# A change to a kernel

A Trainium2 kernel in Tile. Each change is traced through the code before it is run; then its result is given, and at the end why.

## The inputs

From the reference program:

~~~python
kernel_name = 'mk_sandwich_d1_jaxref_r8_fc04b2'
~~~

The reference program's inputs, by name, type and shape:

~~~text
L0_attn_hidden_states: float32 [4, 512, 256]
L0_attn_in_proj_w: float32 [1024, 256]
L0_attn_conv_w: float32 [512, 4]
L0_attn_conv_b: float32 [512]
L0_attn_x_proj_w: float32 [48, 512]
L0_attn_dt_proj_w: float32 [512, 16]
L0_attn_dt_proj_b: float32 [512]
L0_attn_A: float32 [512, 16]
L0_attn_D: float32 [512]
L0_attn_out_proj_w: float32 [256, 512]
L0_ffn_w_router: float32 [256, 16]
L0_ffn_we1: float32 [16, 256, 128]
L0_ffn_we3: float32 [16, 256, 128]
L0_ffn_we2: float32 [16, 128, 256]
L0_ffn_ws1: float32 [256, 512]
L0_ffn_ws3: float32 [256, 512]
L0_ffn_ws2: float32 [512, 256]
~~~

## The kernel

This version passes the check below. Lines that stand in the diff are not repeated here, as marked.

~~~python
from contextlib import ExitStack
import concourse.bass as bass
import concourse.tile as tile
from concourse import mybir
from concourse.bass import ts
from concourse.masks import make_identity
from concourse._compat import with_exitstack
F32 = mybir.dt.float32
AF = mybir.ActivationFunctionType
# ... lines 10 to 15 stand in the diff
R = 16
KC = 4
# ... lines 18 to 322 stand in the diff
    from concourse.bass_utils import run_bass_kernel_spmd
    v = {k: np.asarray(x) for k, x in inputs.items()}
    m, f = "L0_attn_", "L0_ffn_"
# ... lines 326 to 347 stand in the diff
        k: nc.dram_tensor(f"in_{k}", x.shape, mybir.dt.from_np(x.dtype), kind="ExternalInput").ap()
        for k, x in arrays.items()
    }
    out = nc.dram_tensor("out_x", (B, L, D), F32, kind="ExternalOutput").ap()
    with tile.TileContext(nc) as tc:
        mamba_then_moe(tc, aps, out)
    r = run_bass_kernel_spmd(nc, [{f"in_{k}": x for k, x in arrays.items()}], core_ids=[0])
    return r.results[0]["out_x"]
~~~

## The check

Each version is built for the chip and then run in the instruction-level simulator with its race detector on. The run must end, and the outputs must be finite and agree with the reference within bounds. A version can fail by a data race, a semaphore race, a deadlock, NaN or inf, wrong values, a read of memory that it has not written, or a refusal by the build. The simulator fills memory that was never written with NaN and refuses most reads of bytes that still belong to an earlier tile. Tile gives a tile its slot at its first write; tiles of one tag take their slots in the order in which the code first writes them, while other ready work may be reordered; a deadlock over slots is found when the kernel is built.

## Change 1, to the kernel above

~~~diff
--- before.py
+++ after.py
@@ -10,6 +10,7 @@
 ALU = mybir.AluOpType
 AX = mybir.AxisListType
 P = 128
+HP = P // 2
 B, L, D = 4, 512, 256
 DI = 512
 NS = 16
@@ -18,305 +19,526 @@
 E, H, HS = 16, 128, 512
 TOPK = 4
 EPS = 1e-5
-NI = L // P
-NT = B * NI
 CD = D // P
 CI = DI // P
-CH = HS // P
+U = 256
+NU = U // P
+UB = L // U
+N = B * UB
 SG = 2
 NG = NS // SG
+SB = 4
+CH = HS // H
+EX = CH + E
+EB = 4
+NB = EX // EB
+MS = R + 1 + 2 * NS
+SLOTS = CI * NG
 @with_exitstack
 def mamba_then_moe(ctx: ExitStack, tc: tile.TileContext, a: dict, out: bass.AP):
     nc = tc.nc
     V, S, G, T = nc.vector, nc.scalar, nc.gpsimd, nc.tensor
     PSUM = bass.MemoryType.PSUM
+    ctx.enter_context(tc.manual_schedule())
     const = ctx.enter_context(tc.tile_pool(name="const", bufs=1))
-    stat = ctx.enter_context(tc.tile_pool(name="stat", bufs=4))
-    x_all = const.tile([P, NT, D], F32, name="x_all")
-    x_in = a["x"].rearrange("b (i p) d -> p (b i) d", p=P)
-    out_v = out.rearrange("b (i p) d -> p (b i) d", p=P)
-    nc.sync.dma_start(out=x_all[:, 0:NI, :], in_=x_in[:, 0:NI, :])
+    stat = ctx.enter_context(tc.tile_pool(name="stat", bufs=6))
+    work = ctx.enter_context(tc.tile_pool(name="work", bufs=1))
+    dram = ctx.enter_context(tc.tile_pool(name="dram", bufs=3, space=bass.MemoryType.DRAM))
+    ps_e = ctx.enter_context(tc.tile_pool(name="ps_e", bufs=2, space=PSUM))
+    ps_y = ctx.enter_context(tc.tile_pool(name="ps_y", bufs=1, space=PSUM))
+    ps_o = ctx.enter_context(tc.tile_pool(name="ps_o", bufs=1, space=PSUM))
+    ps_h = ctx.enter_context(tc.tile_pool(name="ps_h", bufs=2, space=PSUM))
+    ps_g = ctx.enter_context(tc.tile_pool(name="ps_g", bufs=1, space=PSUM))
+    x_in = a["x"].rearrange("b (h i p) d -> p (b h) i d", p=P, i=NU)
+    out_v = out.rearrange("b (h i p) d -> p (b h) i d", p=P, i=NU)
+    xs = {}
+    def load_x(n):
+        xs[n] = work.tile([P, NU, D], F32, name="x", bufs=5)
+        nc.sync.dma_start(out=xs[n], in_=x_in[:, n])
+    load_x(0)
+    w_in = const.tile([P, CD, 2 * DI], F32, name="w_in")
+    w_in_v = a["w_in"].rearrange("(k p) e -> p k e", p=P)
+    nc.scalar.dma_start(out=w_in[:, :, 0:DI], in_=w_in_v[:, :, 0:DI])
+    chan = const.tile([P, CI, KC + 2 + NS], F32, name="chan")
+    nc.sync.dma_start(out=chan, in_=a["chan"].rearrange("(c p) k -> p c k", p=P))
+    w_x = const.tile([P, CI, MS], F32, name="w_x")
+    nc.sync.dma_start(out=w_x, in_=a["w_x"].rearrange("(c p) k -> p c k", p=P))
+    w_dt = const.tile([R + 1, DI], F32, name="w_dt")
+    nc.sync.dma_start(out=w_dt, in_=a["w_dt"])
+    one_row = const.tile([MS, 1], F32, name="one_row")
+    nc.sync.dma_start(out=one_row, in_=a["one_row"])
+    nc.scalar.dma_start(out=w_in[:, :, DI:], in_=w_in_v[:, :, DI:])
+    load_x(1)
+    w_out = const.tile([P, CI, D], F32, name="w_out")
+    nc.sync.dma_start(out=w_out, in_=a["w_out"].rearrange("(c p) d -> p c d", p=P))
+    w_r = const.tile([P, CD, E], F32, name="w_r")
+    nc.sync.dma_start(out=w_r, in_=a["w_router"].rearrange("(k p) e -> p k e", p=P))
     ident = const.tile([P, P], F32, name="ident")
     make_identity(nc, ident)
-    mhalf = const.tile([P, NI], F32, name="mhalf")
+    mhalf = const.tile([P, NU], F32, name="mhalf")
     G.memset(mhalf, -0.5)
-    def layer_norm_stats(srcs):
-        n = len(srcs)
-        mv = stat.tile([P, NI, 2], F32, name="mv")
+    fold = const.tile([P, HP], F32, name="fold")
+    G.tensor_tensor(fold, ident[:, 0:HP], ident[:, HP:P], ALU.add)
+    before_e = const.tile([P, E, E], F32, name="before_e")
+    G.memset(before_e, 1.0)
+    G.affine_select(
+        out=before_e, in_=before_e, compare_op=ALU.is_gt, fill=0.0, base=0,
+        pattern=[[1, E], [-1, E]], channel_multiplier=0,
+    )
+    carry = const.tile([P, CI, NG, SG], F32, name="carry")
+    tap = [[chan[:, c, k : k + 1] for k in range(KC)] for c in range(CI)]
+    conv_b = [chan[:, c, KC : KC + 1] for c in range(CI)]
+    d_skip = [chan[:, c, KC + 1 : KC + 2] for c in range(CI)]
+    a_state = [[chan[:, c, KC + 2 + s : KC + 3 + s] for s in range(NS)] for c in range(CI)]
+    def stats_of(srcs):
+        mv = stat.tile([P, NU, 2], F32, name="mv")
         for i, s in enumerate(srcs):
             st = stat.tile([P, 6], F32, name="st")
             V.bn_stats(st, s)
             V.bn_aggr(mv[:, i, :], st)
-        rstd = stat.tile([P, NI], F32, name="rstd")
-        var = mv[:, 0:n, 1:2].rearrange("p i o -> p (i o)")
-        G.tensor_scalar(rstd[:, 0:n], var, EPS, None, ALU.add)
-        G.tensor_tensor(rstd[:, 0:n], rstd[:, 0:n], mhalf[:, 0:n], ALU.pow)
-        return [(mv[:, i, 0:1], rstd[:, i : i + 1]) for i in range(n)]
-    def normalize(dst, src, mr):
-        V.tensor_scalar(dst, src, mr[0], mr[1], ALU.subtract, ALU.mult)
-    with ExitStack() as ph1:
-        wp = ph1.enter_context(tc.tile_pool(name="w1", bufs=1))
-        work = ph1.enter_context(tc.tile_pool(name="work", bufs=1))
-        dram = ph1.enter_context(tc.tile_pool(name="dram", bufs=2, space=bass.MemoryType.DRAM))
-        ps_a = ph1.enter_context(tc.tile_pool(name="ps_a", bufs=2, space=PSUM))
-        ps_y = ph1.enter_context(tc.tile_pool(name="ps_y", bufs=2, space=PSUM))
-        ps_g = ph1.enter_context(tc.tile_pool(name="ps_g", bufs=2, space=PSUM))
-        w_in = wp.tile([P, CD, 2 * DI], F32, name="w_in")
-        nc.scalar.dma_start(out=w_in, in_=a["w_in"].rearrange("(k p) e -> p k e", p=P))
-        chan = wp.tile([P, CI, KC + 3 + NS], F32, name="chan")
-        nc.sync.dma_start(out=chan, in_=a["chan"].rearrange("(c p) k -> p c k", p=P))
-        w_x = wp.tile([P, CI, R + 2 * NS], F32, name="w_x")
-        nc.sync.dma_start(out=w_x, in_=a["w_x"].rearrange("(c p) k -> p c k", p=P))
-        w_dt = wp.tile([R, DI], F32, name="w_dt")
-        nc.sync.dma_start(out=w_dt, in_=a["w_dt"])
-        w_out = wp.tile([P, CI, D], F32, name="w_out")
-        nc.sync.dma_start(out=w_out, in_=a["w_out"].rearrange("(c p) d -> p c d", p=P))
-        for b in range(1, B):
-            nc.sync.dma_start(out=x_all[:, ts(b, NI), :], in_=x_in[:, ts(b, NI), :])
-        conv_b = [chan[:, c, KC : KC + 1] for c in range(CI)]
-        dt_b = [chan[:, c, KC + 1 : KC + 2] for c in range(CI)]
-        d_skip = [chan[:, c, KC + 2 : KC + 3] for c in range(CI)]
-        a_state = [[chan[:, c, KC + 3 + s : KC + 4 + s] for s in range(NS)] for c in range(CI)]
-        taps = wp.tile([P, CI, KC, P], F32, name="taps")
-        for c in range(CI):
-            for k in range(KC):
-                V.tensor_scalar_mul(taps[:, c, k, :], ident, chan[:, c, k : k + 1])
-        live = {}
-        def before_scan(b):
-            tiles = [x_all[:, b * NI + i, :] for i in range(NI)]
-            mr = layer_norm_stats(tiles)
-            xn = work.tile([P, NI, D], F32, name="xn")
-            for i in range(NI):
-                normalize(xn[:, i, :], tiles[i], mr[i])
-            yield
-            xn_t = work.tile([P, CD, L], F32, name="xn_t")
+        return mv
+    def rstd_of(mv):
+        rstd = stat.tile([P, NU], F32, name="rstd")
+        G.tensor_scalar(rstd, mv[:, :, 1:2].rearrange("p i o -> p (i o)"), EPS, None, ALU.add)
+        G.tensor_tensor(rstd, rstd, mhalf, ALU.pow)
+        return rstd
+    def normalize(dst, srcs, mv, rstd):
+        for i, s in enumerate(srcs):
+            V.tensor_scalar(
+                dst[:, i, :], s, mv[:, i, 0:1], rstd[:, i : i + 1], ALU.subtract, ALU.mult
+            )
+    def tiles_of(t):
+        return [t[:, i, :] for i in range(NU)]
+    waiting = []
+    def silu_now():
+        for f in waiting:
+            f()
+        waiting.clear()
+    live = {}
+    pads = {}
+    bank = {"held": False}
+    def take(shape):
+        assert not bank["held"]
+        bank["held"] = True
+        return ps_g.tile(shape, F32, name="ps")
+    def free():
+        bank["held"] = False
+    def before(n):
+        steps = []
+        step = steps.append
+        q = {}
+        u = live[n] = {"xt": [], "gate": [], "dt": [], "u": [], "bt": [], "ct": []}
+        def stats():
+            q["mv"] = stats_of(tiles_of(xs[n]))
+            q["rstd"] = rstd_of(q["mv"])
+        def norm():
+            q["xn"] = work.tile([P, NU, D], F32, name="xn")
+            normalize(q["xn"], tiles_of(xs[n]), q["mv"], q["rstd"])
+        def transpose():
+            ps = q["ps"] = take([P, CD, U])
             for k in range(CD):
-                ps = ps_g.tile([P, L], F32, name="ps")
-                for i in range(NI):
-                    T.transpose(ps[:, ts(i, P)], xn[:, i, ts(k, P)], ident)
-                S.copy(xn_t[:, k, :], ps)
-                yield
-            def in_proj(m):
-                ps = ps_g.tile([P, L], F32, name="ps")
+                for i in range(NU):
+                    T.transpose(ps[:, k, ts(i, P)], q["xn"][:, i, ts(k, P)], ident)
+        def evict():
+            q["xn_t"] = work.tile([P, CD, U], F32, name="xn_t")
+            S.copy(q["xn_t"], q["ps"])
+            free()
+        step(stats), step(norm), step(transpose), step(evict)
+        def in_proj(m2):
+            def f():
+                ps = q["ps"] = take([P, 2, U])
+                for j in range(2):
+                    for k in range(CD):
+                        T.matmul(
+                            ps[:, j, :], w_in[:, k, ts(2 * m2 + j, P)], q["xn_t"][:, k, :],
+                            start=k == 0, stop=k == CD - 1,
+                        )
+            return f
+        def pad(m2):
+            def f():
+                xp = work.tile([P, 2, KC - 1 + U], F32, name="xp", bufs=4)
+                if n % UB:
+                    G.tensor_copy(xp[:, :, 0 : KC - 1], pads[m2][:, :, U:])
+                else:
+                    G.memset(xp[:, :, 0 : KC - 1], 0.0)
+                S.copy(xp[:, :, KC - 1 :], q["ps"])
+                pads[m2] = xp
+            return f
+        def conv(m2, j):
+            def f():
+                c, xp, acc = 2 * m2 + j, pads[m2], q["ps"][:, j, :]
+                if j == 0:
+                    q["xc"] = work.tile([P, 2, U], F32, name="xc", bufs=2)
+                V.tensor_scalar(acc, xp[:, j, KC - 1 :], tap[c][KC - 1], conv_b[c], ALU.mult, ALU.add)
+                for k in range(KC - 1):
+                    V.scalar_tensor_tensor(
+                        q["xc"][:, j, :] if k == KC - 2 else acc,
+                        xp[:, j, k : k + U], tap[c][k], acc, ALU.mult, ALU.add,
+                    )
+                if j == 1:
+                    xc = q["xc"]
+                    xt = work.tile([P, 2, U], F32, name="xt", bufs=4)
+                    u["xt"].append(xt)
+                    waiting.append(lambda: S.activation(xt, xc, AF.Silu))
+                    free()
+            return f
+        def gate(m2):
+            def f():
+                raw = work.tile([P, 2, U], F32, name="raw", bufs=2)
+                S.copy(raw, q["ps"])
+                free()
+                t = work.tile([P, 2, U], F32, name="gate", bufs=4)
+                u["gate"].append(t)
+                waiting.append(lambda: S.activation(t, raw, AF.Silu))
+            return f
+        for m2 in range(2):
+            step(in_proj(m2)), step(pad(m2)), step(conv(m2, 0)), step(conv(m2, 1))
+        for m2 in range(2):
+            step(in_proj(2 + m2)), step(gate(m2))
+        if n == 0:
+            step(silu_now)
+        silu_at = len(steps)
+        def x_proj():
+            assert not waiting
+            ps = q["ps"] = take([P, U])
+            for c in range(CI):
+                T.matmul(
+                    ps[0:MS, :], w_x[:, c, :], u["xt"][c // 2][:, c % 2, :], start=c == 0, stop=c == CI - 1
+                )
+        def ssm():
+            t = q["ssm"] = work.tile([MS, U], F32, name="ssm", bufs=2)
+            S.activation(t, q["ps"][0:MS, :], AF.Identity, bias=one_row)
+            free()
+            bc = q["bc"] = dram.tile([2 * NS, U], F32, name="bc")
+            nc.sync.dma_start(out=bc, in_=t[R + 1 :, :])
+        def dt_proj(m2):
+            def f():
+                ps = q["ps"] = take([P, 2, U])
+                for j in range(2):
+                    T.matmul(
+                        ps[:, j, :], w_dt[:, ts(2 * m2 + j, P)], q["ssm"][0 : R + 1, :], start=True, stop=True
+                    )
+            return f
+        def dt_raw():
+            q["raw"] = work.tile([P, 2, U], F32, name="raw", bufs=2)
+            S.copy(q["raw"], q["ps"])
+            free()
+        def softplus():
+            for src in (q["raw"], q["ps"]):
+                t = work.tile([P, 2, U], F32, name="dt", bufs=4)
+                S.activation(t, src, AF.Softplus)
+                u["dt"].append(t)
+            free()
+        def inputs():
+            for m2 in range(2):
+                t = work.tile([P, 2, U], F32, name="u", bufs=4)
+                G.tensor_tensor(t, u["dt"][m2], u["xt"][m2], ALU.mult)
+                u["u"].append(t)
+        def broadcast(g):
+            def f():
+                for lst, nm, r0 in ((u["bt"], "bt", 0), (u["ct"], "ct", NS)):
+                    t = work.tile([P, SB, U], F32, name=nm, bufs=NS // SB + 1)
+                    nc.sync.dma_start(
+                        out=t, in_=q["bc"][r0 + g * SB : r0 + (g + 1) * SB, :].partition_broadcast(P)
+                    )
+                    lst.append(t)
+            return f
+        step(x_proj), step(ssm), step(dt_proj(0)), step(dt_raw), step(dt_proj(1)), step(broadcast(0))
+        step(softplus), step(inputs)
+        for g in range(1, NS // SB):
+            step(broadcast(g))
+        return steps, silu_at
+    ys = {}
+    def fold_y(n, c):
+        def f():
+            t = ys.pop("sum")
+            y = ys["y"] = take([P, U])
+            for i in range(2):
+                T.matmul(y[i * HP : (i + 1) * HP, :], fold, t[:, i, :], start=True, stop=True)
+        return f
+    def close_y(n, c):
+        def f():
+            u = live[n]
+            xt, gate = u["xt"][c // 2][:, c % 2, :], u["gate"][c // 2][:, c % 2, :]
+            V.scalar_tensor_tensor(xt, xt, d_skip[c], ys.pop("y"), ALU.mult, ALU.add)
+            free()
+            G.tensor_tensor(gate, gate, xt, ALU.mult)
+        return f
+    expo, dbxs = {}, {}
+    def exps(k):
+        n, c, g = k // SLOTS, k // NG % CI, k % NG
+        if n == N:
+            return
+        h = expo[k] = ps_e.tile([P, SG, U], F32, name="h")
+        for j in range(SG):
+            S.activation(
+                h[:, j, :], live[n]["dt"][c // 2][:, c % 2, :], AF.Exp, scale=a_state[c][g * SG + j]
+            )
+    def inputs_of(k):
+        n, c, g = k // SLOTS, k // NG % CI, k % NG
+        if n == N:
+            return
+        t = dbxs[k] = work.tile([P, SG, U], F32, name="dbx", bufs=3)
+        ub = live[n]["u"][c // 2][:, c % 2, :].unsqueeze(1).to_broadcast([P, SG, U])
+        bt = live[n]["bt"][g * SG // SB][:, g * SG % SB : g * SG % SB + SG, :]
+        G.tensor_tensor(t, ub, bt, ALU.mult)
+    def scan(k):
+        n, c, g = k // SLOTS, k // NG % CI, k % NG
+        inputs_of(k + 2)
+        h, dbx = expo.pop(k), dbxs.pop(k)
+        for j in range(SG):
+            V.tensor_tensor_scan(
+                h[:, j, :], h[:, j, :], dbx[:, j, :], carry[:, c, g, j : j + 1] if n % UB else 0.0,
+                ALU.mult, ALU.add,
+            )
+        hc = work.tile([P, SG, U], F32, name="hc", bufs=3)
+        V.tensor_tensor(
+            hc, h, live[n]["ct"][g * SG // SB][:, g * SG % SB : g * SG % SB + SG, :], ALU.mult
+        )
+        if g == 0:
+            ys["q"] = ps_y.tile([P, 2, L], F32, name="yq")
+        yq = ys["q"]
+        for j in range(SG):
+            for i in range(2):
+                half = slice(i * HP, (i + 1) * HP)
+                T.matmul(
+                    yq[j * HP : (j + 1) * HP, i, 0:U], ident[half, half], hc[half, j, :],
+                    start=g == 0, stop=g == NG - 1,
+                )
+        if n % UB == 0:
+            S.copy(carry[:, c, g, :], h[:, :, U - 1])
+        exps(k + 2)
+        if g == NG - 1:
+            t = ys["sum"] = work.tile([P, 2, U], F32, name="ysum", bufs=2)
+            S.copy(t, yq[:, :, 0:U])
+    weights = {}
+    def load_w(m):
+        if m == N * NB:
+            return
+        t = weights[m] = work.tile([P, EB, 3 * D], F32, name="we", bufs=2)
+        nc.sync.dma_start(out=t, in_=a["we"][m % NB])
+    def after(n):
+        steps = []
+        step = steps.append
+        q = {}
+        def out_proj(i):
+            def f():
+                if i == 0:
+                    q["ps"] = take([P, NU, D])
+                for c in range(CI):
+                    T.matmul(
+                        q["ps"][:, i, :], live[n]["gate"][c // 2][:, c % 2, ts(i, P)], w_out[:, c, :],
+                        start=c == 0, stop=c == CI - 1,
+                    )
+            return f
+        def stats1():
+            q["mv"] = stats_of(tiles_of(q["ps"]))
+            q["rstd"] = rstd_of(q["mv"])
+        def norm1():
+            o = work.tile([P, NU, D], F32, name="xn")
+            normalize(o, tiles_of(q["ps"]), q["mv"], q["rstd"])
+            free()
+            G.tensor_tensor(xs[n], xs[n], o, ALU.add)
+        def stats2():
+            q["mv"] = stats_of(tiles_of(xs[n]))
+            q["rstd"] = rstd_of(q["mv"])
+        def norm2():
+            q["xn"] = work.tile([P, NU, D], F32, name="xn")
+            normalize(q["xn"], tiles_of(xs[n]), q["mv"], q["rstd"])
+        def transpose():
+            ps = q["ps"] = take([P, CD, U])
+            for k in range(CD):
+                for i in range(NU):
+                    T.transpose(ps[:, k, ts(i, P)], q["xn"][:, i, ts(k, P)], ident)
+        def evict():
+            q["xn_t"] = work.tile([P, CD, U], F32, name="xn_t2", bufs=2)
+            S.copy(q["xn_t"], q["ps"])
+            free()
+        def router():
+            ps = q["ps"] = take([P, NU, E])
+            for i in range(NU):
                 for k in range(CD):
-                    T.matmul(ps, w_in[:, k, ts(m, P)], xn_t[:, k, :], start=k == 0, stop=k == CD - 1)
-                return ps
-            xt, gate, dt = [], [], []
-            pads = {}
-            def conv_in(c):
-                xp = work.tile([P, KC - 1 + L], F32, name="xp", bufs=2)
-                G.memset(xp[:, 0 : KC - 1], 0.0)
-                S.copy(xp[:, KC - 1 :], in_proj(c))
-                pads[c] = xp
-            def conv(c):
-                xp = pads.pop(c)
-                ps = ps_g.tile([P, L], F32, name="ps")
-                for k in range(KC):
-                    T.matmul(ps, taps[:, c, k, :], xp[:, k : k + L], start=k == 0, stop=k == KC - 1)
-                t = work.tile([P, L], F32, name="xt", bufs=6)
-                S.activation(t, ps, AF.Silu, bias=conv_b[c])
-                xt.append(t)
-            conv_in(0)
-            yield
-            for c in range(CI):
-                if c + 1 < CI:
-                    conv_in(c + 1)
-                conv(c)
-                yield
-            ps = ps_g.tile([P, L], F32, name="ps")
-            for c in range(CI):
-                T.matmul(ps[0 : R + 2 * NS, :], w_x[:, c, :], xt[c], start=c == 0, stop=c == CI - 1)
-            ssm = work.tile([R + 2 * NS, L], F32, name="ssm", bufs=2)
-            V.tensor_copy(ssm, ps[0 : R + 2 * NS, :])
-            bc = dram.tile([2 * NS, L], F32, name="bc")
-            nc.sync.dma_start(out=bc, in_=ssm[R:, :])
-            yield
-            for c in range(CI):
-                t = work.tile([P, L], F32, name="gate", bufs=8)
-                S.activation(t, in_proj(CI + c), AF.Silu)
-                gate.append(t)
-                yield
-            bt, ct = [], []
-            for g in range(NG):
-                for what, lst, r0 in (("bt", bt, 0), ("ct", ct, NS)):
-                    t = work.tile([P, SG, L], F32, name=what, bufs=NG + 1)
-                    nc.sync.dma_start(out=t, in_=bc[r0 + g * SG : r0 + (g + 1) * SG, :].partition_broadcast(P))
-                    lst.append(t)
-            for c in range(CI):
-                ps = ps_g.tile([P, L], F32, name="ps")
-                T.matmul(ps, w_dt[:, ts(c, P)], ssm[0:R, :], start=True, stop=True)
-                t = work.tile([P, L], F32, name="dt", bufs=6)
-                S.activation(t, ps, AF.Softplus, bias=dt_b[c])
-                dt.append(t)
-                if c % 2:
-                    yield
-            live[b] = (xt, gate, dt, bt, ct)
-        def scan(b, c, steps):
-            xt, gate, dt, bt, ct = live[b]
-            u = work.tile([P, L], F32, name="u", bufs=2)
-            G.tensor_tensor(u, dt[c], xt[c], ALU.mult)
-            ub = u.unsqueeze(1).to_broadcast([P, SG, L])
-            y = ps_y.tile([P, L], F32, name="y")
-            for g in range(NG):
-                h = ps_a.tile([P, SG, L], F32, name="h")
-                for j in range(SG):
-                    S.activation(h[:, j, :], dt[c], AF.Exp, scale=a_state[c][g * SG + j])
-                dbx = work.tile([P, SG, L], F32, name="dbx", bufs=2)
-                G.tensor_tensor(dbx, ub, bt[g], ALU.mult)
-                for j in range(SG):
-                    V.tensor_tensor_scan(h[:, j, :], h[:, j, :], dbx[:, j, :], 0.0, ALU.mult, ALU.add)
-                hc = work.tile([P, SG, L], F32, name="hc", bufs=2)
-                V.tensor_tensor(hc, h, ct[g], ALU.mult)
-                for j in range(SG):
                     T.matmul(
-                        y, ident, hc[:, j, :], start=g == 0 and j == 0, stop=g == NG - 1 and j == SG - 1
+                        ps[:, i, :], q["xn_t"][:, k, ts(i, P)], w_r[:, k, :], start=k == 0, stop=k == CD - 1
                     )
-                next(steps, None)
-            V.scalar_tensor_tensor(xt[c], xt[c], d_skip[c], y, ALU.mult, ALU.add)
-            G.tensor_tensor(gate[c], gate[c], xt[c], ALU.mult)
-        def after_scan(b):
-            gate = live.pop(b)[1]
-            for half in range(NI // 2):
-                ps = ps_g.tile([P, 2, D], F32, name="ps")
-                for i in range(2):
-                    for c in range(CI):
+        def row(t):
+            return t.unsqueeze(2).to_broadcast([P, NU, E])
+        def logits():
+            lg = q["lg"] = stat.tile([P, NU, E], F32, name="lg")
+            red = q["red"] = stat.tile([P, NU], F32, name="red")
+            V.tensor_copy(lg, q["ps"])
+            free()
+            V.tensor_reduce(red, lg, AX.X, ALU.max)
+            V.tensor_tensor(lg, lg, row(red), ALU.subtract)
+            S.activation(lg, lg, AF.Exp)
+        def rank():
+            lg = q["lg"]
+            p_j = lg.unsqueeze(2).to_broadcast([P, NU, E, E])
+            p_e = lg.unsqueeze(3).to_broadcast([P, NU, E, E])
+            gt = work.tile([P, NU, E, E], F32, name="gt")
+            V.tensor_tensor(gt, p_j, p_e, ALU.is_gt)
+            eq = work.tile([P, NU, E, E], F32, name="eq")
+            V.tensor_tensor(eq, p_j, p_e, ALU.is_equal)
+            V.tensor_tensor(eq, eq, before_e.unsqueeze(1).to_broadcast([P, NU, E, E]), ALU.mult)
+            V.tensor_tensor(gt, gt, eq, ALU.add)
+            q["gt"] = gt
+        def choose():
+            lg, red = q["lg"], q["red"]
+            rk = stat.tile([P, NU, E], F32, name="rk")
+            V.tensor_reduce(rk, q["gt"], AX.X, ALU.add)
+            V.scalar_tensor_tensor(lg, rk, TOPK - 0.5, lg, ALU.is_lt, ALU.mult)
+            V.tensor_reduce(red, lg, AX.X, ALU.add)
+            V.reciprocal(red, red)
+            V.tensor_scalar_mul(red, red, TOPK / (TOPK + 1))
+            V.tensor_tensor(lg, lg, row(red), ALU.mult)
+        def turn():
+            ps = q["ps"] = take([P, U])
+            for i in range(NU):
+                T.transpose(ps[0:E, ts(i, P)], q["lg"][:, i, :], ident)
+        def weigh():
+            t = work.tile([E, U], F32, name="cw_t")
+            S.copy(t, q["ps"][0:E, :])
+            free()
+            cw = dram.tile([E, U], F32, name="cw")
+            nc.sync.dma_start(out=cw, in_=t)
+            q["cw"] = []
+            for m in range(E // EB):
+                t = work.tile([P, EB, U], F32, name="cwb", bufs=3)
+                nc.sync.dma_start(out=t, in_=cw[m * EB : (m + 1) * EB, :].partition_broadcast(P))
+                q["cw"].append(t)
+        chain = [stats2, norm2, transpose, evict, router, logits, rank, choose, turn, weigh]
+        step(out_proj(0)), step(out_proj(1)), step(stats1), step(norm1)
+        for f in chain[:4]:
+            step(f)
+        def hidden(m, w, j2):
+            def f():
+                if m == 0 and w == 0 and j2 == 0:
+                    q["h"] = {}
+                ps = q["h"][w, j2] = ps_h.tile([P, 2, U], F32, name="hid")
+                for j in range(2):
+                    for k in range(CD):
                         T.matmul(
-                            ps[:, i, :], gate[c][:, ts(2 * half + i, P)], w_out[:, c, :],
-                            start=c == 0, stop=c == CI - 1,
+                            ps[:, j, :], weights[n * NB + m][:, 2 * j2 + j, ts(2 * w + k, P)],
+                            q["xn_t"][:, k, :], start=k == 0, stop=k == CD - 1,
                         )
-                mr = layer_norm_stats([ps[:, i, :] for i in range(2)])
-                for i in range(2):
-                    t = b * NI + 2 * half + i
-                    o = work.tile([P, D], F32, name="o", bufs=2)
-                    normalize(o, ps[:, i, :], mr[i])
-                    G.tensor_tensor(x_all[:, t, :], x_all[:, t, :], o, ALU.add)
-                yield
-        def chain(*gens):
-            for g in gens:
-                yield from g
-        for _ in before_scan(0):
-            pass
-        for b in range(B):
-            steps = chain(
-                *([after_scan(b - 1)] if b > 0 else []), *([before_scan(b + 1)] if b + 1 < B else [])
+            return f
+        def silus(m):
+            def f():
+                q["s"] = []
+                for j2 in range(2):
+                    s = work.tile([P, 2, U], F32, name="s", bufs=3)
+                    S.activation(s, q["h"][0, j2], AF.Silu)
+                    q["s"].append(s)
+                silu_now()
+            return f
+        def product(m, j2):
+            def f():
+                g = work.tile([P, 2, U], F32, name="g", bufs=5)
+                if m == 0:
+                    V.scalar_tensor_tensor(
+                        g, q["h"][1, j2], 1.0 / (TOPK + 1), q["s"][j2], ALU.mult, ALU.mult
+                    )
+                else:
+                    V.tensor_tensor(g, q["h"][1, j2], q["s"][j2], ALU.mult)
+                    G.tensor_tensor(g, g, q["cw"][m - 1][:, 2 * j2 : 2 * j2 + 2, :], ALU.mult)
+                q["g", m, j2] = g
+            return f
+        def down(m, j2):
+            def f():
+                if m == 0 and j2 == 0:
+                    q["o"] = ps_o.tile([P, NU, D], F32, name="po")
+                g = q.pop(("g", m, j2))
+                for j in range(2):
+                    e = EB * m + 2 * j2 + j
+                    for i in range(NU):
+                        T.matmul(
+                            q["o"][:, i, :], g[:, j, ts(i, P)], weights[n * NB + m][:, 2 * j2 + j, 2 * D :],
+                            start=e == 0 and i == 0, stop=e == EX - 1, skip_group_check=True,
+                        )
+                if j2 == 1:
+                    load_w(n * NB + m + 2)
+            return f
+        rest = iter(chain[4:])
+        def also():
+            f = next(rest, None)
+            if f:
+                step(f)
+        for m in range(NB):
+            step(hidden(m, 0, 0))
+            if m:
+                step(down(m - 1, 0))
+            else:
+                also()
+            step(hidden(m, 0, 1))
+            if m == 0:
+                also()
+            step(silus(m))
+            if m:
+                step(down(m - 1, 1))
+            else:
+                also()
+            step(hidden(m, 1, 0))
+            if m == 0:
+                also()
+            step(product(m, 0))
+            step(hidden(m, 1, 1))
+            if m == 0:
+                also()
+            step(product(m, 1))
+            if m == 0:
+                also()
+        step(down(NB - 1, 0)), step(down(NB - 1, 1))
+        def finish():
+            q["mv"] = stats_of(tiles_of(q["o"]))
+            q["rstd"] = rstd_of(q["mv"])
+        def store():
+            o = work.tile([P, NU, D], F32, name="res", bufs=2)
+            normalize(o, tiles_of(q["o"]), q["mv"], q["rstd"])
+            G.tensor_tensor(o, o, xs[n], ALU.add)
+            nc.sync.dma_start(out=out_v[:, n], in_=o)
+        step(finish), step(store)
+        return steps
+    def spread(steps, first, last):
+        return [(first + i * (last - first) // len(steps), f) for i, f in enumerate(steps)]
+    load_w(0), load_w(1)
+    for f in before(0)[0]:
+        f()
+    for k in range(2):
+        exps(k), inputs_of(k)
+    for n in range(N):
+        folds = []
+        for c in range(CI - 1):
+            folds += [((c + 1) * NG, fold_y(n, c)), ((c + 1) * NG + 1, close_y(n, c))]
+        streams = [folds]
+        if n > 0:
+            streams.append(
+                [(0, fold_y(n - 1, CI - 1)), (1, close_y(n - 1, CI - 1))] + spread(after(n - 1), 2, SLOTS)
             )
-            for c in range(CI):
-                scan(b, c, steps if c > 0 else iter(()))
-            for _ in steps:
-                pass
-        for _ in after_scan(B - 1):
-            pass
-    wp = ctx.enter_context(tc.tile_pool(name="w2", bufs=1))
-    work = ctx.enter_context(tc.tile_pool(name="work2", bufs=2))
-    ps_h = ctx.enter_context(tc.tile_pool(name="ps_h", bufs=2, space=PSUM))
-    ps_o = ctx.enter_context(tc.tile_pool(name="ps_o", bufs=2, space=PSUM))
-    w_r = wp.tile([P, CD, E], F32, name="w_r")
-    nc.sync.dma_start(out=w_r, in_=a["w_router"].rearrange("(k p) e -> p k e", p=P))
-    ws1 = wp.tile([P, CD, HS], F32, name="ws1")
-    nc.sync.dma_start(out=ws1, in_=a["ws1"].rearrange("(k p) h -> p k h", p=P))
-    ws3 = wp.tile([P, CD, HS], F32, name="ws3")
-    nc.sync.dma_start(out=ws3, in_=a["ws3"].rearrange("(k p) h -> p k h", p=P))
-    ws2 = wp.tile([P, CH, D], F32, name="ws2")
-    nc.sync.dma_start(out=ws2, in_=a["ws2"].rearrange("(c p) d -> p c d", p=P))
-    we1, we3, we2 = [], [], []
-    for e0 in range(0, E, 2):
-        t1 = wp.tile([P, 2, CD, H], F32, name=f"we1_{e0}")
-        nc.sync.dma_start(out=t1, in_=a["we1"][e0 : e0 + 2].rearrange("e (k p) h -> p (e k) h", p=P))
-        t3 = wp.tile([P, 2, CD, H], F32, name=f"we3_{e0}")
-        nc.sync.dma_start(out=t3, in_=a["we3"][e0 : e0 + 2].rearrange("e (k p) h -> p (e k) h", p=P))
-        t2 = wp.tile([P, 2, D], F32, name=f"we2_{e0}")
-        nc.sync.dma_start(out=t2, in_=a["we2"][e0 : e0 + 2].rearrange("e p d -> p e d"))
-        for j in range(2):
-            we1.append(t1[:, j])
-            we3.append(t3[:, j])
-            we2.append(t2[:, j])
-    before = wp.tile([P, E, E], F32, name="before")
-    G.memset(before, 1.0)
-    G.affine_select(
-        out=before, in_=before, compare_op=ALU.is_gt, fill=0.0, base=0,
-        pattern=[[1, E], [-1, E]], channel_multiplier=0,
-    )
-    xn_t = wp.tile([P, CD, B * L], F32, name="xn_t2")
-    logits = wp.tile([P, NT, E], F32, name="logits")
-    cw = wp.tile([P, NT, E], F32, name="cw")
-    for b in range(B):
-        tiles = [x_all[:, b * NI + i, :] for i in range(NI)]
-        mr = layer_norm_stats(tiles)
-        xn = work.tile([P, NI, D], F32, name="xn2")
-        for i in range(NI):
-            normalize(xn[:, i, :], tiles[i], mr[i])
-        for k in range(CD):
-            ps = ps_h.tile([P, L], F32, name="h1")
-            for i in range(NI):
-                T.transpose(ps[:, ts(i, P)], xn[:, i, ts(k, P)], ident)
-            S.copy(xn_t[:, k, ts(b, L)], ps)
-        ps = ps_h.tile([P, NI, E], F32, name="h3")
-        for i in range(NI):
-            for k in range(CD):
-                T.matmul(
-                    ps[:, i, :], xn_t[:, k, ts(b * NI + i, P)], w_r[:, k, :], start=k == 0, stop=k == CD - 1
-                )
-        V.tensor_copy(logits[:, ts(b, NI), :], ps)
-    def row(t):
-        return t.unsqueeze(2).to_broadcast([P, NT, E])
-    red = wp.tile([P, NT], F32, name="red")
-    V.tensor_reduce(red, logits, AX.X, ALU.max)
-    V.tensor_tensor(logits, logits, row(red), ALU.subtract)
-    S.activation(logits, logits, AF.Exp)
-    V.tensor_reduce(red, logits, AX.X, ALU.add)
-    V.reciprocal(red, red)
-    V.tensor_tensor(logits, logits, row(red), ALU.mult)
-    rank = wp.tile([P, NT, E], F32, name="rank")
-    for b in range(B):
-        p = logits[:, ts(b, NI), :]
-        p_j = p.unsqueeze(2).to_broadcast([P, NI, E, E])
-        p_e = p.unsqueeze(3).to_broadcast([P, NI, E, E])
-        gt = work.tile([P, NI, E, E], F32, name="gt")
-        V.tensor_tensor(gt, p_j, p_e, ALU.is_gt)
-        eq = work.tile([P, NI, E, E], F32, name="eq")
-        V.tensor_tensor(eq, p_j, p_e, ALU.is_equal)
-        V.tensor_tensor(eq, eq, before.unsqueeze(1).to_broadcast([P, NI, E, E]), ALU.mult)
-        V.tensor_tensor(gt, gt, eq, ALU.add)
-        V.tensor_reduce(rank[:, ts(b, NI), :], gt, AX.X, ALU.add)
-    V.scalar_tensor_tensor(cw, rank, TOPK - 0.5, logits, ALU.is_lt, ALU.mult)
-    V.tensor_reduce(red, cw, AX.X, ALU.add)
-    V.reciprocal(red, red)
-    V.tensor_scalar_mul(red, red, TOPK / (TOPK + 1))
-    V.tensor_tensor(cw, cw, row(red), ALU.mult)
-    def hidden(dst, w1, w3, b):
-        h1 = ps_h.tile([P, L], F32, name="h1")
-        h3 = ps_h.tile([P, L], F32, name="h3")
-        for ps, w in ((h1, w1), (h3, w3)):
-            for k in range(CD):
-                T.matmul(ps, w[:, k, :], xn_t[:, k, ts(b, L)], start=k == 0, stop=k == CD - 1)
-        s = work.tile([P, L], F32, name="s")
-        S.activation(s, h1, AF.Silu)
-        V.tensor_tensor(dst, h3, s, ALU.mult)
-    for b in range(B):
-        acc = work.tile([P, NI, D], F32, name="acc")
-        gs = work.tile([P, CH, L], F32, name="gs")
-        for c in range(CH):
-            hidden(gs[:, c, :], ws1[:, :, ts(c, P)], ws3[:, :, ts(c, P)], b)
-        ps = ps_o.tile([P, NI, D], F32, name="po")
-        for i in range(NI):
-            for c in range(CH):
-                T.matmul(ps[:, i, :], gs[:, c, ts(i, P)], ws2[:, c, :], start=c == 0, stop=c == CH - 1)
-        S.mul(acc, ps, 1.0 / (TOPK + 1))
-        for e in range(E):
-            g = work.tile([P, L], F32, name="g")
-            hidden(g, we1[e], we3[e], b)
-            ps = ps_o.tile([P, NI, D], F32, name="po")
-            for i in range(NI):
-                T.matmul(ps[:, i, :], g[:, ts(i, P)], we2[e], start=True, stop=True)
-            for i in range(NI):
-                V.scalar_tensor_tensor(
-                    acc[:, i, :], ps[:, i, :], cw[:, b * NI + i, e : e + 1], acc[:, i, :], ALU.mult, ALU.add
-                )
-        mr = layer_norm_stats([acc[:, i, :] for i in range(NI)])
-        for i in range(NI):
-            normalize(acc[:, i, :], acc[:, i, :], mr[i])
-            G.tensor_tensor(acc[:, i, :], acc[:, i, :], x_all[:, b * NI + i, :], ALU.add)
-        nc.sync.dma_start(out=out_v[:, ts(b, NI), :], in_=acc)
+        if n + 1 < N:
+            steps, cut = before(n + 1)
+            streams.append(spread(steps[:cut], 0, 16))
+            if n == 0:
+                streams[-1].append((16, silu_now))
+            streams[-1] += spread(steps[cut:], 18, SLOTS - 2)
+        for k in range(SLOTS + 1):
+            if k < SLOTS:
+                scan(n * SLOTS + k)
+            if k == 0 and n + 2 < N:
+                load_x(n + 2)
+            more = True
+            while more:
+                more = False
+                for i, st in enumerate(streams):
+                    while st and (st[0][0] <= k or k == SLOTS) and bank.get("by", i) == i:
+                        bank["by"] = i
+                        st.pop(0)[1]()
+                        if not bank["held"]:
+                            bank.pop("by")
+                        more = True
+        assert not any(streams)
+    fold_y(N - 1, CI - 1)(), close_y(N - 1, CI - 1)()
+    for f in after(N - 1):
+        f()
 def kernel(**inputs):
     import numpy as np
     import concourse.bacc as bacc
@@ -326,22 +548,33 @@
     arrays = {
         "x": v[m + "hidden_states"],
         "w_in": v[m + "in_proj_w"].T,
-        "w_x": v[m + "x_proj_w"].T,
-        "w_dt": v[m + "dt_proj_w"].T,
+        "w_x": np.insert(v[m + "x_proj_w"].T, R, 0.0, axis=1),
+        "one_row": np.eye(MS, 1, -R, dtype=np.float32),
+        "w_dt": np.concatenate([v[m + "dt_proj_w"].T, v[m + "dt_proj_b"][None]]),
         "w_out": v[m + "out_proj_w"].T,
         "chan": np.concatenate(
             [
                 v[m + "conv_w"],
                 v[m + "conv_b"][:, None],
-                v[m + "dt_proj_b"][:, None],
                 v[m + "D"][:, None],
                 v[m + "A"],
             ],
             axis=1,
         ),
     }
-    for n in ("w_router", "we1", "we3", "we2", "ws1", "ws3", "ws2"):
-        arrays[n] = v[f + n]
+    arrays["w_router"] = v[f + "w_router"]
+    def up(w, ws):
+        w = np.concatenate([ws.reshape(D, CH, H).transpose(1, 0, 2), w])
+        return w.reshape(EX, CD, P, H).transpose(0, 2, 1, 3).reshape(EX, P, CD * H)
+    we = np.concatenate(
+        [
+            up(v[f + "we1"], v[f + "ws1"]),
+            up(v[f + "we3"], v[f + "ws3"]),
+            np.concatenate([v[f + "ws2"].reshape(CH, H, D), v[f + "we2"]]),
+        ],
+        axis=2,
+    )
+    arrays["we"] = we.reshape(NB, EB, P, 3 * D).transpose(0, 2, 1, 3)
     arrays = {k: np.ascontiguousarray(x) for k, x in arrays.items()}
     nc = bacc.Bacc("TRN2", target_bir_lowering=False, num_devices=1)
     aps = {
~~~

### Trace

1. The diff, in order.
   - Constants: `U = 256`, `NU = 2`, `UB = 2`, `N = 8`, `EX = 20`, `NB = 5`, `SLOTS = CI * NG = 32`.
   - Pools: `manual_schedule()`; one `work` pool with default `bufs=1`; PSUM pools `ps_e` 2, `ps_y` 1, `ps_o` 1, `ps_h` 2, `ps_g` 1.
   - Loads and constants: new `one_row`, `fold`, `before_e`, `carry`; `w_dt` gains a bias row.
   - `before(n)`: a list of steps; tags `xn`, `xn_t`, `xp`, `xc`, `xt`, `raw`, `gate`, `ssm`, `dt`, `u`, `bt`, `ct`; the `ps` bank through `take`/`free`.
   - `scan`, `exps`, `fold_y`, `close_y`: tags `h`, `dbx`, `hc`, `yq`, `ysum`.
   - `after(n)`: a list of steps; tags `xn` again, `xn_t2`, `hid`, `po`, `s`, `g`, `we`, `cwb`, `res`.
   - The main loop interleaves streams by slot `k`.
   - Host: packed `we`, `w_x`, `one_row`.

2. PSUM space. `h` is 2·256·4 = 2 KiB in two buffers, 2 banks. `yq` is [P, 2, 512], 2 banks. `po` takes 1, `hid` 2, `ps` 1. The total is 8 of 8, so it fits.

3. SBUF space, bytes per partition.
   - `work`: x 10240, xn 2048, xn_t 2048, xp 4·2080 = 8320, xc 4096, xt 8192, gate 8192, raw 4096, ssm 2048, dt 8192, u 8192, bt and ct 40960, dbx and hc 12288, ysum 4096, we 24576, xn_t2 4096, gt and eq 4096, cw_t 1024, cwb 12288, s 6144, g 10240, res 4096. The sum is 189568.
   - `const`: 8192+352+800+2048+32+4096+128+512+32+256+1024+256 = 17728.
   - `stat`: six buffers of 32+32+32+128+32+128, which is 2304.
   - The total is 209600 against about 208 KiB. It fits by about 3 KiB.

4. Do the split matmuls into `yq` collide? `yq[j * HP : (j + 1) * HP, i, 0:U]` reads `ident[half, half]`, so row tile i writes only bank i, since `yq` has a 512-column pitch. The Trainium skill's PSUM page forbids different row tiles in one bank at once, and here each row tile has its own bank. `start=g == 0` is per bank and quadrant pair, so no group clears another. Closed.

5. Does `start=e == 0 and i == 0` in `down` lose the i=1 half? The PSUM page says a first matmul clears the bits over the whole bank, and a later one without the flag overwrites where the bit is clear. The i=1 half is overwritten at e=0 and then accumulates. Closed.

6. Engine legality. GpSimd touches only SBUF: `rstd_of`, `norm1`'s add, `close_y`'s gate product and the `cw` product all take SBUF tiles. VectorE instructions name one PSUM input at most: conv's `acc`, `h`, `y`, `q["h"][1, j2]`. Legal.

7. Does `x_proj`'s `assert not waiting` hold? `after` has 8 + 13 + 36 + 4 = 61 steps, so step i falls at 2 + 30i//61. `silus(2)` is i=33, slot 18. `before`'s `gate(1)` is at slot 15 and `x_proj` at 18. Folds hold the bank over slots 16 to 17, and at 18 stream 1 runs `silus(2)`, which empties `waiting`, before stream 2 runs `x_proj`. For n=0, `silu_now` (due at 16) runs at 17. The assert holds.

8. The `ct` ring has 5 buffers. `broadcast(3)` falls at 18 + 120//11 = 28 and takes the slot of the current `ct[2]`, which scan slot 29 (g=5, 10//4 = 2) still reads. Is that a cycle? The DMA would wait for slot 29's VectorE multiply, and that multiply needs nothing from this DMA: its `dbx` was made at slot 27. A wait, but no cycle through these lines if engines keep only their own orders.

9. The tag `xn` has one buffer and three writers: `norm` in `before` (`q["xn"] = work.tile([P, NU, D], F32, name="xn")`), `norm1` in `after` (`o = work.tile([P, NU, D], F32, name="xn")`) and `norm2`. Can two lives overlap when streams interleave? The first trips with n=1, streams [folds, after(0), before(2)]:
   - k=0: stream 1 runs `fold_y(0, 3)`, which takes the bank; `by` = 1. Stream 2 is blocked.
   - k=1: stream 1 runs `close_y`, which frees the bank; its next step is due at 2. Stream 2 runs `stats` (due 0) and `norm` (due 1, as 16 steps span 0 to 16). `norm` writes `xn`, call it X_B. Its reader, `transpose`, is due at 2.
   - k=2: stream 1 runs `out_proj(0)` (takes `ps`, call it Q_A), `out_proj(1)` and `stats1` (2 + 60//61 = 2). The bank stays held, so stream 2's `transpose` is blocked.
   - k=3: stream 1 goes first and runs `norm1` (2 + 90//61 = 3). It creates a second `xn`, X_A, written by `normalize(o, tiles_of(q["ps"]), ...)`, then calls `free()`. Only then does stream 2 run `transpose`: `take` makes a new `ps`, Q_B, and reads X_B.

10. Does Python's `free()` order anything on the chip? It only clears a flag at trace time. The real waits are over slots:
   - X_A's first write (VectorE in `norm1`) needs X_B's one slot, so it waits for TensorE's `transpose` of X_B.
   - That transpose first writes Q_B in `ps_g` (`bufs=1`), so it waits for Q_A's last reader.
   - Q_A's last reader is the same `norm1` `normalize`, which writes X_A.

   The cycle is `norm1` → `transpose` → `norm1`. First writes follow code order within each tag (X_B before X_A, Q_A before Q_B), so moving other work does not break it.

11. Could the tags differ? Explicit names stand for tags here: in one scope, `t` is used with `name="bt"` and `name="ct"`, with buffers counted per name. `norm1` and `norm` both say "xn" in the same `work` pool, with no `bufs` override. The slot is shared.

12. Does n=0 escape it? It has no `after` stream, so trouble first appears at n=1 and would recur through n=6. `norm2` at k=4 follows stream 2's transpose and adds nothing.

13. Weighing. Space, bank use, accumulation and the `waiting` assert close. Step 8 is a delay only. The `xn`/`ps` cycle in steps 9 and 10 is fixed by the deterministic trace order and holds on every schedule. The forecast is a deadlock over slots, found at build time.

Verdict before the run: it deadlocks (chance of passing: 5 in 100).

### Result

The version deadlocked.

~~~text
DeadlockException: Deadlock detected!
Tile xn_932 (needed by I-933, InstTensorScalarPtr from kernel.py::107) is waiting for a slot of tag 'xn' (without tag= or offset=, a tile's tag is its name) of pool 'work' (bufs=1); all of that tag's slots are held by xn_884.
Tile ps_946 (needed by I-947, InstMatmult from kernel.py::141) is waiting for a slot of tag 'ps' (without tag= or offset=, a tile's tag is its name) of pool 'ps_g' (bufs=1); all of that tag's slots are held by ps_900.
If the tiles on a line above must be live at the same time, raise bufs= for their tag or give some of them another tag.
  line 585, in kernel: with tile.TileContext(nc) as tc:
~~~

## Trying a fix

Steps 9 and 10 found this fault. The message's `xn_932` is X_A, waiting on `xn_884`, X_B; `ps_946` is Q_B, waiting on `ps_900`, Q_A. `norm1` must write outside `xn`; the two-buffer tag `res` has its shape and stays within its own stream.

~~~diff
--- before.py
+++ after.py
@@ -336,5 +336,5 @@
             q["rstd"] = rstd_of(q["mv"])
         def norm1():
-            o = work.tile([P, NU, D], F32, name="xn")
+            o = work.tile([P, NU, D], F32, name="res", bufs=2)
             normalize(o, tiles_of(q["ps"]), q["mv"], q["rstd"])
             free()
~~~

`norm1` now waits only for an earlier `res` tile, so Q_A is released and X_B's transpose can run. SBUF stays at 209600 bytes. `norm2` still shares `xn`, but is due at slot 4, after stream 2's transpose at 3, and its own transpose follows at 4. The fourth `cwb` waits for `product(1, j2)`, whose weights were loaded earlier. Numerical faults or races that the build failure hid remain the main risk. Chance of passing: 80 in 100.

The patched version passed the check.

The run confirms that moving `norm1` off `xn` breaks the cycle, and that the other shared buffers and the values pass; nothing ran on a chip. The patch cures the fault without added space. The try's sentence that `norm1` must write outside `xn` is too strong: the message also offers more buffers, and a second `xn` buffer would take 2048 bytes, within the margin of step 3. That version was not run. It gives up some independence of the `res` buffers, since `norm1` and `store` now share two. `norm2` still shares `xn` with `norm`, safe here through the order of their slots in `k`; a name of its own would be sturdier.

## Why change 1 failed

The deciding rule is that a tag's slot passes on only when the earlier tile is done with. It comes from the message and the check's text. Before the change, `after_scan` wrote its normalised tile under its own tag `o` with two buffers, `ps_g` had two `ps` buffers, and `chain` finished `after_scan(b - 1)` before it began `before_scan(b + 1)`, so these steps did not interleave.

On a chip. The build stops while the instructions are being ordered, so no program exists and nothing reaches a chip.

The trace in hindsight. The forecast of the deadlock was right, by the true cause: steps 9 and 10 hold. The result also confirms step 11's reading that a tile's name is its tag. Step 8 was left conditional on "if engines keep only their own orders"; the patched version keeps `broadcast(3)` and the five `ct` buffers as they were and passed, so that wait closes no cycle in it. The space totals of steps 2 and 3 fit as well, since the patch adds no bytes and the build went through.

To carry over. When interleaved step streams share more than one tag, in SBUF or in PSUM, and the buffers of those tags can all be held at once, list for each new tile who must finish before its slot frees, and follow those waits across all the shared tags in the traced order; a flag kept in Python while tracing releases nothing.
